# A change to a kernel

A Trainium2 kernel in Tile for eight cores. Each change is traced through the code before it is run; then its result is given, and at the end why.

## The inputs

From the reference program:

~~~python
kernel_name = 'mk_seq_preln_d1_jaxref_r8_99ad74'
_drawn_inputs = setup_float32
def setup_float32(seed: int=0):
    np.random.seed(seed)
    _w = jnp.asarray
    def _L0_attn_setup():
        import jax, jax.numpy as jnp
        import numpy as np
        import math
        HIDDEN = 512
        NUM_HEADS = 32
        HEAD_DIM = HIDDEN // NUM_HEADS
        SCALE = 1.0 / HEAD_DIM
        def _alibi_slopes(n_heads: int) -> np.ndarray:
            cp2 = 2 ** math.floor(math.log2(n_heads))
            base = 2 ** (-2 ** (-(math.log2(cp2) - 3)))
            slopes = base ** np.arange(1, cp2 + 1, dtype=np.float32)
            if cp2 != n_heads:
                extra_base = 2 ** (-2 ** (-(math.log2(2 * cp2) - 3)))
                n_rem = min(cp2, n_heads - cp2)
                extra = extra_base ** np.arange(1, 1 + 2 * n_rem, 2, dtype=np.float32)
                slopes = np.concatenate([slopes, extra])
            return slopes.astype(np.float32)
        key = jax.random.key(0)
        k1, k2, k3, k4, k5 = jax.random.split(key, 5)
        B, S = (2, 256)
        return {'hidden_states': jax.random.normal(k1, (B, S, HIDDEN), dtype=jnp.float32), 'w_attn': jax.random.normal(k2, (HIDDEN, 3 * HIDDEN), dtype=jnp.float32) * 0.02, 'b_attn': jnp.zeros((3 * HIDDEN,), dtype=jnp.float32), 'w_proj': jax.random.normal(k3, (HIDDEN, HIDDEN), dtype=jnp.float32) * 0.02, 'b_proj': jnp.zeros((HIDDEN,), dtype=jnp.float32)}
    _L0_attn_in = _L0_attn_setup()
    def _L0_ffn_setup():
        import jax, jax.numpy as jnp
        import numpy as np
        HIDDEN = 512
        INTER = 1376
        key = jax.random.key(0)
        k0, k1, k2, k3 = jax.random.split(key, 4)
        scale_h = 1.0 / np.sqrt(HIDDEN)
        scale_i = 1.0 / np.sqrt(INTER)
        return {'x': jax.random.normal(k0, (4, 32, HIDDEN), dtype=jnp.float32), 'w_gate': jax.random.normal(k1, (INTER, HIDDEN), dtype=jnp.float32) * scale_h, 'w_up': jax.random.normal(k2, (INTER, HIDDEN), dtype=jnp.float32) * scale_h, 'w_down': jax.random.normal(k3, (HIDDEN, INTER), dtype=jnp.float32) * scale_i}
    _L0_ffn_in = _L0_ffn_setup()
    _d = {'L0_attn_hidden_states': _L0_attn_in['hidden_states'], 'L0_attn_w_attn': _L0_attn_in['w_attn'], 'L0_attn_b_attn': _L0_attn_in['b_attn'], 'L0_attn_w_proj': _L0_attn_in['w_proj'], 'L0_attn_b_proj': _L0_attn_in['b_proj'], 'L0_ffn_w_gate': _L0_ffn_in['w_gate'], 'L0_ffn_w_up': _L0_ffn_in['w_up'], 'L0_ffn_w_down': _L0_ffn_in['w_down']}
    _x0 = _d['L0_attn_hidden_states']
    _d['L0_attn_hidden_states'] = jax.random.normal(jax.random.fold_in(jax.random.key(0), 1), (4, 512, 512), dtype=_x0.dtype)
    del _x0
    return _d
def setup_float32(seed=0):
    import zlib
    import numpy as np
    out = dict(_drawn_inputs(seed))
    spreads = {'L0_attn_b_attn': (0.0, 0.1), 'L0_attn_b_proj': (0.0, 0.1)}
    factors = {}
    for name, (base, spread) in spreads.items():
        noise = np.random.default_rng([zlib.crc32(name.encode()), seed]).standard_normal(out[name].shape)
        drawn = base * np.exp(spread * noise) if base else spread * noise
        out[name] = jnp.asarray(drawn.astype(out[name].dtype))
    for name, factor in factors.items():
        out[name] = (out[name] * factor).astype(out[name].dtype)
    return out
def setup_inputs():
    return {k: jnp.asarray(v).astype(jnp.bfloat16) for k, v in setup_float32(0).items()}
~~~

## The kernel

This version passes the check below. Parts that the changes do not touch are left out, as marked.

~~~python
import numpy as np
import ml_dtypes
import concourse.bass as bass
import concourse.tile as tile
from concourse import mybir
from concourse.kernels.custom_comms.operand import get_peer_info
from concourse.libnrt import PhysicalAddress, logical_to_physical_core_id
F32 = mybir.dt.float32
BF16 = mybir.dt.bfloat16
ACT = mybir.ActivationFunctionType
ALU = mybir.AluOpType
PSUM = bass.MemoryType.PSUM
ENG = mybir.EngineType
S, H, NH, HD, P = 512, 512, 32, 16, 128
NL = 16
NIT = 11
VC = 17
LIMIT = 15.0
WIDE = 12
EPS = 1e-5
GROUP = [list(range(8))]
UNITS = (
# ... lines 23 to 25 left out
def input_shard_spec():
    batch = ("core_a", "core_b")
    return {
        "L0_attn_hidden_states": (batch, None, None),
        "L0_ffn_w_gate": (None, batch),
        "L0_ffn_w_up": (None, batch),
        "L0_ffn_w_down": (batch, None),
    }
def _slopes():
    return ((2.0 ** (-0.25)) ** np.arange(1, NH + 1, dtype=np.float64)).reshape(2, 1, NL)
def _decay_table():
    sl = _slopes()
    p = np.arange(P).reshape(1, P, 1)
    lift = np.maximum(0.0, 127.0 * sl - 43.0)
    tab = np.zeros((2, P, 5, NL))
    tab[:, :, 0, :] = np.exp(sl * (p - 127) + lift)
    for d in range(1, 4):
        tab[:, :, d, :] = np.exp(-128.0 * d * sl)
    tab[:, :, 4, :] = sl
    return tab.astype(np.float32)
def _rel_table():
    q = np.arange(S).reshape(S, 1)
    k = np.arange(S).reshape(1, S)
    rel = np.where(k <= q, (k - q).astype(np.float64), -1e30)
    return rel.reshape(4, P, S).astype(np.float32)
# ... lines 51 to 58 left out
    rows = np.arange(P)
# ... lines 60 to 65 left out
def _head_blocks():
    m = np.zeros((P, 8), dtype=np.float32)
    for p in range(P):
        m[p, p // 16] = 1.0 / 16.0
    return m.astype(ml_dtypes.bfloat16)
def _head_masks():
    m = np.zeros((P, 2), dtype=np.float32)
    for p in range(P):
        m[p, (p // 16) % 2] = 1.0 / 16.0
    return m
def vidx(d, kt):
    return (0, 4, 7, 9)[d] + kt
def peer(arm, rank):
    dst = PhysicalAddress.from_phys(
        logical_to_physical_core_id(arm.logical - arm.logical % 8 + rank, 0), node_id=arm.pa.node_id
    )
    info = get_peer_info(arm.pa, dst)
    return {"pid": info.peer_pid, "routing_id": info.peer_routing_id, "dma_engine_mask": info.peer_dma_mask}
def lanes(arm, rank):
    return bin(peer(arm, rank)["dma_engine_mask"]).count("1")
def kernel(tc, ins, outs):
# ... lines 87 to 100 left out
    with (
        tc.tile_pool(name="const", bufs=1) as cp,
        tc.tile_pool(name="work", bufs=2) as wp,
        tc.tile_pool(name="prob", bufs=20) as pp,
        tc.tile_pool(name="psc", bufs=2, space=PSUM) as psc,
        tc.tile_pool(name="psa", bufs=2, space=PSUM) as psa,
        tc.tile_pool(name="psv", bufs=2, space=PSUM) as psv,
    ):
        xt = cp.tile([P, 4, H], BF16, name="xt")
        xv = x[0].rearrange("(t p) h -> t p h", p=P)
        for t in range(4):
            (nc.sync if t % 2 == 0 else nc.scalar).dma_start(out=xt[:, t, :], in_=xv[t])
        ident = cp.tile([P, P], BF16, name="ident")
        nc.scalar.dma_start(out=ident[:], in_=ident_d[:])
        mhalf = cp.tile([P, 2], F32, name="mhalf")
        nc.vector.memset(mhalf[:], -0.5)
        scr = cp.tile([P, 2], F32, name="scr")
        nc.scalar.activation(out=scr[:], in_=mhalf[:], func=ACT.Exp)
        par = nc.sync.snap(nc.sync.partition_id() % 2)
        wq = cp.tile([P, 4, 3, 2 * P], BF16, name="wq")
        wq_v = w_attn.rearrange("(k p) (j two c) -> two p k j c", p=P, j=3, two=2)
        wg_n = cp.tile([P, 6, P], BF16, name="wg_n")
        wu_n = cp.tile([P, 6, P], BF16, name="wu_n")
        wd_n = cp.tile([P, 768], BF16, name="wd_n")
        brow = cp.tile([1, 6, P], BF16, name="brow")
        wtab = cp.tile([P, 5, NL], F32, name="wtab")
# ... lines 127 to 136 left out
        hm = cp.tile([P, 2], F32, name="hm")
# ... lines 138 to 143 left out
        xres = cp.tile([P, 2, H], BF16, name="xres")
# ... lines 145 to 147 left out
        wpj = cp.tile([P, 4, H], BF16, name="wpj")
        nc.sync.dma_start(out=wpj[:], in_=w_proj.rearrange("(k p) h -> p k h", p=P))
        bpr = cp.tile([1, H], BF16, name="bpr")
        nc.sync.dma_start(out=bpr[:], in_=b_proj[:].unsqueeze(0))
        km = cp.tile([P, 2, 4, S], BF16, name="km")
        warm = cp.tile([P, 512], BF16, name="warm")
        nc.vector.memset(warm[:], 0.0)
        nc.gpsimd.memset(km[:, 1].bitcast(F32), 0.0)
        one = cp.tile([1, P], BF16, name="one")
        nc.vector.memset(one[:], 1.0)
        nc.vector.memset(km[:, 0].bitcast(F32), 0.0)
        vp = cp.tile([P, 10, NL, VC], BF16, name="vp")
        blk = cp.tile([P, 8], BF16, name="blk")
        nc.sync.dma_start(out=blk[:], in_=blk_d[:])
        wgt = cp.tile([P, 8, 768], BF16, name="wgt")
        wud = cp.tile([P, 8, 1536], BF16, name="wud")
        xatt = [cp.tile([P, 2, 2, P], BF16, name=f"xatt{c}") for c in range(2)]
        yall = [cp.tile([P, 8, H], BF16, name="yall0")] + [cp.tile([P, 8, H // 2], BF16, name=f"yall1{h}") for h in range(2)]
        att = [cp.tile([P, 2, 2, P], BF16, name=f"att{c}") for c in range(2)]
        for t in yall[1:]:
            nc.gpsimd.memset(t[:].bitcast(F32), 0.0)
        def stoke(n):
            wu = psa.tile([P, 512], F32, name="wu", tag="acc")
            for _ in range(n):
                nc.tensor.matmul(wu[:], lhsT=warm[:, 0:P], rhs=warm[:], start=True, stop=True)
        stoke(11)
        xnT = cp.tile([P, 4, S], BF16, name="xnT")
        xst = cp.tile([P, 3, 6], F32, name="xst")
        xmv = cp.tile([P, 4, 2], F32, name="xmv")
        xsl = cp.tile([P, 8], F32, name="xsl")
        xrs = [cp.tile([P, 2], F32, name=f"xrs{u}") for u in range(2)]
        def mv_x(tt):
            return xsl[:, 0:2] if tt == 1 else xmv[:, tt, :]
        def stats_x(tt):
            st = xst[:, tt, :] if tt < 3 else xsl[:, 0:6]
            nc.vector.bn_stats(out=st, in_=xt[:, tt, :])
            nc.vector.bn_aggr(out=mv_x(tt), in_=st)
            u, t = divmod(tt, 2)
            nc.vector.tensor_scalar_add(out=xrs[u][:, t : t + 1], in0=mv_x(tt)[:, 1:2], scalar1=EPS)
        def rstd_x(u):
            nc.gpsimd.tensor_tensor(out=xrs[u][:], in0=xrs[u][:], in1=mhalf[:], op=ALU.pow)
        xn_of = {}
        def norm_x(tt):
            u, t = divmod(tt, 2)
            xn = wp.tile([P, H], BF16, name="xn", tag="xn", bufs=4)
            nc.vector.tensor_scalar(
                out=xn[:], in0=xt[:, tt, :], scalar1=mv_x(tt)[:, 0:1], scalar2=xrs[u][:, t : t + 1], op0=ALU.subtract,
                op1=ALU.mult,
            )
            xn_of[tt] = xn
        def transpose_x(tt, pool, tag):
            xn = xn_of[tt]
            pt = pool.tile([P, 4, P], BF16, name="pt", tag=tag)
            for k in range(4):
                nc.tensor.transpose(pt[:, k, :], xn[:, k * P : (k + 1) * P], ident[:])
            (nc.vector.tensor_copy if tt == 0 else nc.scalar.copy)(out=xnT[:, :, tt * P : (tt + 1) * P], in_=pt[:])
        qm = cp.tile([P, 2, 2, S], BF16, name="qm")
        kT = cp.tile([P, 2, S], BF16, name="kT")
        peak = cp.tile([P, 2, 2, 2], F32, name="peak")
        def spread(i, put):
            for g in range(4):
                rows = slice(32 * g, 32 * g + 32)
                put(km[rows, i, g, :], rows, i)
        bcol = cp.tile([P, 8], F32, name="bcol")
        def bias_columns():
            pb = psa.tile([P, 6], F32, name="pbc", tag="acc")
            for n in range(6):
                nc.tensor.matmul(pb[:, n : n + 1], lhsT=brow[0:1, n, :], rhs=one[:, 0:1], start=True, stop=True)
            nc.scalar.copy(out=bcol[:, 0:6], in_=pb[:])
            nc.scalar.activation(out=bcol[:, 6:8], in_=pb[:, 0:2], func=ACT.Abs)
        def qk_proj(u, i):
            pq = psv.tile([P, 256], F32, name="pq", tag="pv")
            pk = psa.tile([P, 256], F32, name="pk", tag="acc")
            toks = slice(256 * u, 256 * u + 256)
            for j, dst in ((0, pq), (1, pk)):
                for k in range(4):
                    nc.tensor.matmul(
                        dst[:], lhsT=wq[:, k, j, i * P : (i + 1) * P], rhs=xnT[:, k, toks], start=k == 0, stop=k == 3
                    )
            (nc.vector.tensor_copy if (u, i) == (0, 1) else nc.scalar.copy)(out=kT[:, i, toks], in_=pk[:])
            nc.vector.scalar_tensor_tensor(
                out=qm[:, i, :, toks],
                in0=pq[:].unsqueeze(1).to_broadcast([P, 2, 256]),
                scalar=bcol[:, i : i + 1],
                in1=hm[:].unsqueeze(2).to_broadcast([P, 2, 256]),
                op0=ALU.add,
                op1=ALU.mult,
            )
            for j, src in ((0, pq), (1, pk)):
                nc.vector.tensor_reduce(
                    out=peak[:, u, j, i : i + 1], in_=src[:], axis=mybir.AxisListType.X, op=ALU.max,
                    apply_absolute_value=True,
                )
        def bound():
            top = cp.tile([P, 2], F32, name="top")
            prod = cp.tile([P, 2, 2], BF16, name="prod")
            okf = cp.tile([1, 33], F32, name="okf")
            oki = cp.tile([1, 1], mybir.dt.int32, name="oki")
            nc.vector.tensor_tensor(out=top[:], in0=peak[:, 0, 1, :], in1=peak[:, 1, 1, :], op=ALU.max)
            nc.vector.tensor_tensor(
                out=peak[:, :, 0, :], in0=peak[:, :, 0, :], in1=bcol[:, 6:8].unsqueeze(1).to_broadcast([P, 2, 2]),
                op=ALU.add,
            )
            nc.vector.tensor_tensor(
                out=prod[:], in0=peak[:, :, 0, :], in1=top[:].unsqueeze(1).to_broadcast([P, 2, 2]), op=ALU.mult
            )
            pb = psa.tile([1, 32], F32, name="pb", tag="acc")
            for n in range(4):
                nc.tensor.matmul(
                    pb[:, 8 * n : 8 * n + 8], lhsT=prod[:, n // 2, n % 2 : n % 2 + 1], rhs=blk[:], start=True, stop=True
                )
            nc.vector.tensor_scalar(
                out=okf[:, 0:32], in0=pb[:], scalar1=LIMIT, scalar2=1.0, op0=ALU.is_le, op1=ALU.min, accum_out=okf[:, 32:33]
            )
            nc.vector.tensor_copy(out=oki[:], in_=okf[:, 32:33])
            return oki
        def v_proj(kt, pool, tag):
            pv = pool.tile([P, 2 * P], F32, name="pvp", tag=tag)
            for k in range(4):
                nc.tensor.matmul(
                    pv[:], lhsT=xnT[:, k, kt * P : (kt + 1) * P], rhs=wq[:, k, 2, :], start=k == 0, stop=k == 3
                )
            return pv
        def v_store(kt, pv):
            nc.vector.tensor_tensor(
                out=vp[:, vidx(0, kt), :, 0:16],
                in0=pv[:].rearrange("p (h d) -> p h d", h=NL),
                in1=wtab[:, 0, :].unsqueeze(2).to_broadcast([P, NL, 16]),
                op=ALU.mult,
            )
        def v_scale(d, kt):
            nc.gpsimd.tensor_tensor(
                out=vp[:, vidx(d, kt), :, :],
                in0=vp[:, vidx(0, kt), :, :],
                in1=wtab[:, d, :].unsqueeze(2).to_broadcast([P, NL, VC]),
                op=ALU.mult,
            )
        mine = cp.tile([P, 768], BF16, name="mine")
        mined = cp.tile([P, 1536], BF16, name="mined")
        def weight_prep(j, pool, tag):
            src = (wg_n, wu_n, wd_n)[j]
            pt = pool.tile([P, 6, P], BF16, name="wt", tag=tag)
            for m in range(6):
                blk = src[:, m, :] if j < 2 else src[:, m * P : (m + 1) * P]
                nc.tensor.transpose(pt[:, m, :], blk, ident[:])
            return pt
        def weight_copy(j, pt):
            dst = mined[:, (j - 1) * 768 : j * 768] if j > 0 else mine[:]
            nc.vector.tensor_copy(out=dst, in_=pt[:].rearrange("p m q -> p (m q)"))
        def weight_send(cc, dst, src, sem, local):
            inc = cc.remote_dma_broadcast_einops(
                dst[:], src[:], remote_sem=sem, repeat="R p f -> S p R f", local_sem=local
            )
            cc.wait_inc(sem, inc, acquire=[dst[:]])
        def scores(c, kind, i, kt, gp, wide):
            sc = psc.tile([P, 2, 512], F32, name="sc", tag="sc")
            parts = [(i, 2 * c, 2, 0)] if kind == "full" else [(0, kt, 1, 0), (1, kt, 1, 256)]
            for ii, t, n, o in parts:
                for g in range(2):
                    rg = 2 * gp + g
                    cols = slice(kt * P, (kt + 1) * P)
                    rows = slice(0, P) if wide else slice(32 * rg, 32 * rg + 32)
                    nc.tensor.matmul(
                        sc[:, g, o : o + 256 * n],
                        lhsT=km[:, ii, rg, cols] if wide else kT[rows, ii, cols],
                        rhs=qm[rows, ii, :, t * P : (t + n) * P],
                        start=True,
                        stop=True,
                    )
            pt = pp.tile([P, 2, 2, 2, P], BF16, name="pt", tag="pt")
            nc.scalar.activation(out=pt[:].rearrange("p g t h q -> p (g t h q)"), in_=sc[:].rearrange("p g f -> p (g f)"), func=ACT.Exp)
            if kt >= 2 * c:
                dg = pt[:].rearrange("p g h t q -> p (g h) t q")[:, :, 0, :] if kind == "full" else pt[:].rearrange("p g i h q -> p (g i h) q")
                nc.gpsimd.affine_select(
                    out=dg, in_=dg, pattern=[[0, dg.shape[1]], [1, P]], compare_op=ALU.is_ge, fill=0.0, base=0,
                    channel_multiplier=-1,
                )
            return pt
        pvt = {}
        seen = {}
        def attend(c, kind, i, kt, gp, pt):
            total = (2 * c + 1) * 16 + 8
            parts = [(i, 2 * c, 0), (i, 2 * c + 1, 1)] if kind == "full" else [(0, kt, 0), (1, kt, 1)]
            for ii, t, s in parts:
                if (c, ii) not in pvt:
                    pvt[c, ii] = psv.tile([P, 2, 8, VC], F32, name="pv", tag="pv")
                    seen[c, ii] = 0
                for g in range(2):
                    for hh in range(2):
                        h = 2 * (2 * gp + g) + hh
                        n = seen[c, ii] = seen[c, ii] + 1
                        nc.tensor.matmul(
                            pvt[c, ii][:, t - 2 * c, h, :],
                            lhsT=pt[:, g, hh, s, :] if kind == "full" else pt[:, g, s, hh, :],
                            rhs=vp[:, vidx(t - kt, kt), 8 * ii + h, :],
                            start=n == 1,
                            stop=n == total,
                        )
                if seen[c, ii] == total:
                    normalize(c, ii, pvt[c, ii])
        def normalize(c, i, pv):
            rd = wp.tile([P, 2, 8], F32, name="rd", tag="rd")
            nc.vector.reciprocal(out=rd[:], in_=pv[:, :, :, 16])
            nc.vector.tensor_tensor(
                out=att[c][:, :, i, :].rearrange("p t (h d) -> p t h d", d=HD),
                in0=pv[:, :, :, 0:HD],
                in1=rd[:].unsqueeze(3).to_broadcast([P, 2, 8, HD]),
                op=ALU.mult,
            )
        def exchange(cc, c, parts, sem, local):
            n = 0
            for arm in tc.SwitchCoreId([ENG.Pool], n=128):
                r = arm.logical % 8
                pr = r % 2
                to = peer(arm, r ^ 1)
                n = 0
                for i in parts:
                    cc.remote_dma(xatt[c][:, pr, i, :], att[c][:, 1 - pr, i, :], remote_sem=sem, local_sem=local, **to)
                    n += lanes(arm, r ^ 1)
                for i in parts:
                    nc.gpsimd.tensor_copy(out=xatt[c][:, pr, i, :], in_=att[c][:, pr, i, :])
                cc.wait_inc(
                    local, n, acquire_for_writing=[att[c][:, 1 - pr, i, :] for i in parts], block_collective=True
                )
            cc.wait_inc(sem, n, acquire=[xatt[c][:, h, i, :] for h in range(2) for i in parts])
        sent = {}
        def send_out(cc, piece, y, sem, rows, cols, queues):
            sent[piece] = y
            dst = yall[piece]
            src_v = dst[:].rearrange("p (b two) h -> two p b h", two=2)
            dst_v = out[:, rows, cols].rearrange("b (two p) h -> two p b h", two=2)
            def store():
                for two in range(2):
                    queues[two].dma_start(out=dst_v[two], in_=src_v[two])
            for arm in tc.SwitchCoreId([ENG.Pool] + ([ENG.SP] if piece == 0 else []), n=128):
# ... lines 383 to 387 left out
                if r == 0:
                    tot = 0
                    for s in range(8):
# ... lines 391 to 393 left out
                        tot += bin(get_peer_info(pa, arm.pa).peer_dma_mask).count("1")
                    cc.wait_inc(sem, tot, acquire=[dst[:]])
                    if piece == 0:
                        store()
                if piece == 2:
                    for p in (1, 2):
                        cc.wait_inc(
                            cc.sems[12 + p], lanes(arm, 0), acquire_for_writing=[sent[p][:]], block_collective=True
                        )
            if piece > 0:
                store()
        def post(cc, c, pp_, pg_, width):
            pool, tag = pp_
            po = pool.tile([P, 512], F32, name="po", tag=tag)
# ... lines 408 to 410 left out
            attnT = wp.tile([P, 4, P], BF16, name="attnT", tag="attnT")
            for part in ((0, 1),) if c == 0 else ((0,), (1,)):
                n0, nn = 2 * part[0], 2 * len(part)
                pt = pool.tile([P, 4, P], BF16, name="ptp", tag=tag)
# ... lines 415 to 431 left out
            st = wp.tile([P, 6], F32, name="st", tag="stb")
            mv = wp.tile([P, 2], F32, name="mv", tag="mvb")
            rs = wp.tile([P, 1], F32, name="rs", tag="rsb")
            xn = wp.tile([P, H], BF16, name="xn2", tag="xn2")
            x1 = wp.tile([P, H], F32, name="x1", tag="x1")
# ... lines 437 to 444 left out
            pt = pool.tile([P, 4, P], BF16, name="pt2", tag=tag)
            x2T = wp.tile([P, 4, P], BF16, name="x2T", tag="x2T")
# ... lines 447 to 461 left out
            hT = wp.tile([P, NIT, P], BF16, name="hT", tag="hT")
            b0 = 0
            for nb in (2, 2, 2, 2, 2, 1) if c == 0 else (4, 4, 2, 1):
                if c == 1 and nb <= 2:
                    pg = psv.tile([P, 2, 2, P], F32, name="pgs", tag="pv")
                else:
                    pg = pool.tile([P, 2, width, P], F32, name="pg", tag=tag)
# ... lines 469 to 483 left out
                th = wp.tile([P, 4, P], F32, name="th", tag="th")
# ... lines 485 to 493 left out
            for hcol in range(ncol):
                js = 4 // ncol
                pd = psa.tile([P, js, P], F32, name="pd", tag="acc")
                for it in range(NIT):
                    half, m = (0, it) if it < 5 else (1, it - 5)
                    nc.tensor.matmul(
                        pd[:],
                        lhsT=hT[:, it, :],
                        rhs=wud[:].rearrange("p (j two) f -> p j two f", two=2)[
                            :, js * hcol : js * hcol + js, half, 768 + m * P : 768 + m * P + P
                        ],
# ... lines 505 to 509 left out
                y = wp.tile([P, w], BF16, name="y", tag=f"y{c}")
# ... lines 511 to 515 left out
                send_out(
                    cc, piece, y, cc.sems[5 + piece], slice(2 * c * P, (2 * c + 2) * P),
                    slice(hcol * w, hcol * w + w), [nc.sync, nc.scalar if piece == 2 else nc.sync],
                )
        def pump(gen, n):
            for _ in range(n):
                if next(gen, "end") == "end":
                    return
        todo = [(c, *un, gp) for c in range(2) for un in UNITS[c] for gp in range(2)]
        made = []
        done = [0]
        def produce(n):
            for _ in range(n):
                if len(made) < len(todo):
                    made.append(scores(*todo[len(made)], len(made) >= WIDE))
        def consume(n):
            for _ in range(n):
                attend(*todo[done[0]], made[done[0]])
                done[0] += 1
        pv23 = []
        def exact():
            vraw = cp.tile([P, 4, NL, HD], BF16, name="vraw")
            slow = cp.tile([P, 4, NL, VC], BF16, name="slow")
            rw = cp.tile([P, NL], F32, name="rw")
            rel = cp.tile([P, S], F32, name="rel")
            sb = cp.tile([P, S], F32, name="sb")
            pr = cp.tile([P, S], BF16, name="pr")
            prT = cp.tile([P, 4, P], BF16, name="prT")
            qs = cp.tile([P, P], BF16, name="qs")
            ks = cp.tile([P, S], BF16, name="ks")
            vs = cp.tile([P, 4, HD], BF16, name="vs")
            tiny = cp.tile([P, 4], F32, name="tiny")
            nc.vector.memset(slow[:], 1.0)
            for kt in (2, 3):
                nc.vector.tensor_copy(out=vraw[:, kt], in_=pv23[kt - 2][:].rearrange("p (h d) -> p h d", d=HD))
            for kt in range(2):
                nc.vector.reciprocal(out=rw[:], in_=vp[:, vidx(0, kt), :, 16])
                nc.vector.tensor_tensor(
                    out=vraw[:, kt], in0=vp[:, vidx(0, kt), :, 0:HD], in1=rw[:].unsqueeze(2).to_broadcast([P, NL, HD]),
                    op=ALU.mult,
                )
            for i in range(2):
                spread(i, lambda dst, rows, i: nc.vector.tensor_copy(out=dst, in_=kT[rows, i, :]))
            with tc.For_i(0, 4) as t:
                nc.sync.dma_start(out=rel[:], in_=rel_d[bass.ds(t, 1)].squeeze(0))
                with tc.For_i(0, 2) as i, tc.For_i(0, 4) as g, tc.For_i(0, 2) as hh:
                    one = [bass.ds(i, 1), bass.ds(g, 1), bass.ds(hh, 1)]
                    nc.vector.tensor_copy(
                        out=qs[:],
                        in_=qm[:].rearrange("p i h (t q) -> p i h t q", q=P)[:, one[0], one[2], bass.ds(t, 1), :]
                        .squeeze(3).squeeze(2).squeeze(1),
                    )
                    nc.vector.tensor_copy(out=ks[:], in_=km[:, one[0], one[1], :].squeeze(2).squeeze(1))
                    nc.vector.tensor_copy(
                        out=vs[:],
                        in_=vraw[:].rearrange("p k (i g h) d -> p i g h k d", i=2, h=2)[:, one[0], one[1], one[2]]
                        .squeeze(3).squeeze(2).squeeze(1),
                    )
# ... lines 574 to 578 left out
                    ps = psc.tile([P, S], F32, name="xs", tag="sc")
# ... lines 580 to 589 left out
                    px = psc.tile([P, 4, P], BF16, name="px", tag="sc")
                    for kt in range(4):
                        nc.tensor.transpose(px[:, kt, :], pr[:, kt * P : (kt + 1) * P], ident[:])
                    nc.vector.tensor_copy(out=prT[:], in_=px[:])
                    po = psc.tile([P, HD], F32, name="xo", tag="sc")
                    for kt in range(4):
                        nc.tensor.matmul(
                            po[:], lhsT=prT[:, kt, :], rhs=vs[:, kt, :], start=kt == 0, stop=kt == 3
                        )
                    nc.vector.reciprocal(out=tiny[:, 2:3], in_=tiny[:, 1:2])
                    nc.vector.tensor_scalar(
                        out=slow[:].rearrange("p t (i g h) d -> p t i g h d", i=2, h=2)[
                            :, bass.ds(t, 1), one[0], one[1], one[2], 0:HD
                        ].squeeze(4).squeeze(3).squeeze(2).squeeze(1),
                        in0=po[:], scalar1=tiny[:, 2:3], scalar2=None, op0=ALU.mult,
                    )
            nc.sync.dma_start(out=kT[:].rearrange("p i (t k) -> p i t k", t=4), in_=kcode_d[:])
            nc.sync.dma_start(out=qm[:].rearrange("p i h (t q) -> p i h t q", q=P), in_=qcode_d[:])
            nc.vector.memset(vp[:, 4:10], 0.0)
            nc.vector.memset(wtab[:, 1:4, :], 0.0)
            nc.vector.memset(wtab[:, 0, :], 1.0)
            for kt in (2, 3):
                nc.vector.tensor_copy(
                    out=pv23[kt - 2][:].rearrange("p (h d) -> p h d", d=HD), in_=slow[:, kt, :, 0:HD]
                )
            nc.vector.memset(mined[:], 0.0)
            nc.vector.tensor_copy(out=vp[:, 0:4], in_=slow[:])
            for t in range(2):
                for i in range(2):
                    nc.vector.tensor_copy(
                        out=att[0][:, t, i, :].rearrange("p (h d) -> p h d", d=HD), in_=slow[:, t, 8 * i : 8 * i + 8, 0:HD]
                    )
            for (c, kind, i, kt, gp), pt in list(zip(todo, made))[done[0] :]:
                nc.vector.memset(pt[:], 0.0)
                if kt >= 2 * c:
                    for s in range(1 if kind == "full" else 2):
                        for g in range(2):
                            nc.vector.tensor_copy(
                                out=pt[:, g, :, s, :] if kind == "full" else pt[:, g, s], in_=ident[:].unsqueeze(1).to_broadcast([P, 2, P])
                            )
        with tc.collective(
            replica_groups=GROUP,
            shared_outs=[wgt[:], wud[:], xatt[0][:], xatt[1][:]] + [t[:] for t in yall],
            sems=15,
        ) as cc:
            for tt in range(2):
                stats_x(tt)
            rstd_x(0)
            stats_x(2)
            for tt in range(2):
                norm_x(tt)
            stats_x(3)
            rstd_x(1)
            nc.gpsimd.tensor_copy(
                out=vp[:, 0:4, :, 16], in_=wtab[:, 0, :].unsqueeze(1).to_broadcast([P, 4, NL])
            )
            for t in range(2):
                transpose_x(t, psc, "sc")
                stoke(1)
            bias_columns()
            qk_proj(0, 0)
            produce(2)
            qk_proj(0, 1)
            produce(1)
            for t in range(2, 4):
                norm_x(t)
            weight_copy(0, weight_prep(0, psv, "pv"))
            weight_send(cc, wgt, mine, cc.sems[0], cc.sems[8])
            produce(1)
            v_store(0, v_proj(0, psa, "acc"))
            v_scale(1, 0)
            produce(1)
            v_store(1, v_proj(1, psa, "acc"))
            for t in range(2, 4):
                transpose_x(t, psa, "acc")
            produce(1)
            qk_proj(1, 0)
            produce(1)
            qk_proj(1, 1)
            produce(1)
            with tc.high_priority():
                oki = bound()
            consume(4)
            produce(1)
            consume(2)
            for d, kt in ((2, 0), (1, 1), (3, 0), (2, 1)):
                v_scale(d, kt)
            pv23.append(v_proj(2, psa, "acc"))
            produce(1)
            pv23.append(v_proj(3, psa, "acc"))
            wt = [weight_prep(j, psv, "pv") for j in (1, 2)]
            safe = nc.values_load(oki[0:1, 0:1], min_val=0, max_val=1)
            with tc.If(safe == 0):
                exact()
            exchange(cc, 0, [0, 1], cc.sems[2], cc.sems[10])
            first = post(cc, 0, (psa, "acc"), (psa, "acc"), 2)
            last = post(cc, 1, (psv, "pv"), (psc, "sc"), 4)
            produce(2)
            for j in (1, 2):
                weight_copy(j, wt[j - 1])
            weight_send(cc, wud, mined, cc.sems[1], cc.sems[9])
            v_store(2, pv23[0])
            v_store(3, pv23[1])
            v_scale(1, 2)
            for i in range(2):
                spread(i, lambda dst, rows, i: nc.vector.tensor_copy(out=dst, in_=kT[rows, i, :]))
            for n in (1, 1, 0, 1, 1, 1, 1, 1):
                consume(1)
                produce(1)
                pump(first, n)
            exchange(cc, 1, [0], cc.sems[3], cc.sems[11])
            for n in (2, 2, 2, 2, 1, 0):
                produce(1)
                consume(1)
                pump(first, n)
            with tc.high_priority():
                pump(last, 1)
            exchange(cc, 1, [1], cc.sems[4], cc.sems[12])
            for s, src in enumerate((mine, mined)):
                cc.wait_inc(
                    cc.sems[8 + s], nc.gpsimd.remote_dma_broadcast_local_sem_inc,
                    acquire_for_writing=[src[:]], block_collective=True,
                )
            nc.gpsimd.memset(wud[0:32].rearrange("p (j two) f -> p j two f", two=2)[:, :, 1, 768:896], 0.0)
            with tc.high_priority():
                pump(last, 1)
            pump(first, 3)
            with tc.high_priority():
                pump(last, 1)
            pump(first, 3)
            with tc.high_priority():
                pump(last, 1)
            pump(first, 1000)
            pump(last, 1000)
~~~

## The check

Each version is built for the chip and then run in the instruction-level simulator with its race detector on. The run must end, and the outputs must be finite and agree with the reference within bounds. A version can fail by a data race, a semaphore race, a deadlock, NaN or inf, wrong values, a read of memory that it has not written, or a refusal by the build. The simulator fills memory that was never written with NaN and refuses most reads of bytes that still belong to an earlier tile. Tile gives a tile its slot at its first write; tiles of one tag take their slots in the order in which the code first writes them, while other ready work may be reordered; a deadlock over slots is found when the kernel is built. The race detector takes semaphore waits and drains, with what follows from them, as order. Queue order serves between TensorE's matmuls and transposes, except in the row-tile case below; on another engine it does not order a compute instruction's write after an earlier compute instruction's read, whatever the distance. It also counts as data races, when nothing orders them, two engines on one PSUM bank and 32-partition quadrant, reads included; two matmuls from different row tiles of one tiling mode into one bank and quadrant; and two Pool instructions in which different Q7 cores both read or both write the same 16 partitions, the cores being counted from each operand's start partition. A wait on an engine's compute instruction covers its earlier compute instructions. Most reads of SBUF or PSUM bytes last written under another tensor's name are refused, padding included.

## Change 1, to the kernel above

~~~diff
--- before.py
+++ after.py
@@ -170,20 +170,15 @@
             wu = psa.tile([P, 512], F32, name="wu", tag="acc")
             for _ in range(n):
                 nc.tensor.matmul(wu[:], lhsT=warm[:, 0:P], rhs=warm[:], start=True, stop=True)
-        stoke(11)
         xnT = cp.tile([P, 4, S], BF16, name="xnT")
-        xst = cp.tile([P, 3, 6], F32, name="xst")
+        xst = cp.tile([P, 4, 6], F32, name="xst")
         xmv = cp.tile([P, 4, 2], F32, name="xmv")
-        xsl = cp.tile([P, 8], F32, name="xsl")
         xrs = [cp.tile([P, 2], F32, name=f"xrs{u}") for u in range(2)]
-        def mv_x(tt):
-            return xsl[:, 0:2] if tt == 1 else xmv[:, tt, :]
         def stats_x(tt):
-            st = xst[:, tt, :] if tt < 3 else xsl[:, 0:6]
-            nc.vector.bn_stats(out=st, in_=xt[:, tt, :])
-            nc.vector.bn_aggr(out=mv_x(tt), in_=st)
+            nc.vector.bn_stats(out=xst[:, tt, :], in_=xt[:, tt, :])
+            nc.vector.bn_aggr(out=xmv[:, tt, :], in_=xst[:, tt, :])
             u, t = divmod(tt, 2)
-            nc.vector.tensor_scalar_add(out=xrs[u][:, t : t + 1], in0=mv_x(tt)[:, 1:2], scalar1=EPS)
+            nc.vector.tensor_scalar_add(out=xrs[u][:, t : t + 1], in0=xmv[:, tt, 1:2], scalar1=EPS)
         def rstd_x(u):
             nc.gpsimd.tensor_tensor(out=xrs[u][:], in0=xrs[u][:], in1=mhalf[:], op=ALU.pow)
         xn_of = {}
@@ -191,16 +186,21 @@
             u, t = divmod(tt, 2)
             xn = wp.tile([P, H], BF16, name="xn", tag="xn", bufs=4)
             nc.vector.tensor_scalar(
-                out=xn[:], in0=xt[:, tt, :], scalar1=mv_x(tt)[:, 0:1], scalar2=xrs[u][:, t : t + 1], op0=ALU.subtract,
+                out=xn[:], in0=xt[:, tt, :], scalar1=xmv[:, tt, 0:1], scalar2=xrs[u][:, t : t + 1], op0=ALU.subtract,
                 op1=ALU.mult,
             )
             xn_of[tt] = xn
-        def transpose_x(tt, pool, tag):
-            xn = xn_of[tt]
-            pt = pool.tile([P, 4, P], BF16, name="pt", tag=tag)
-            for k in range(4):
-                nc.tensor.transpose(pt[:, k, :], xn[:, k * P : (k + 1) * P], ident[:])
-            (nc.vector.tensor_copy if tt == 0 else nc.scalar.copy)(out=xnT[:, :, tt * P : (tt + 1) * P], in_=pt[:])
+        def transpose_x(tts, pool, tag):
+            pt = pool.tile([P, len(tts), 4, P], BF16, name="pt", tag=tag)
+            for n, tt in enumerate(tts):
+                for k in range(4):
+                    nc.tensor.transpose(pt[:, n, k, :], xn_of[tt][:, k * P : (k + 1) * P], ident[:])
+            return pt
+        def transpose_copy(tts, pt, put):
+            put(
+                out=xnT[:, :, tts[0] * P : (tts[-1] + 1) * P].rearrange("p k (t q) -> p t k q", q=P),
+                in_=pt[:],
+            )
         qm = cp.tile([P, 2, 2, S], BF16, name="qm")
         kT = cp.tile([P, 2, S], BF16, name="kT")
         peak = cp.tile([P, 2, 2, 2], F32, name="peak")
@@ -215,29 +215,35 @@
                 nc.tensor.matmul(pb[:, n : n + 1], lhsT=brow[0:1, n, :], rhs=one[:, 0:1], start=True, stop=True)
             nc.scalar.copy(out=bcol[:, 0:6], in_=pb[:])
             nc.scalar.activation(out=bcol[:, 6:8], in_=pb[:, 0:2], func=ACT.Abs)
-        def qk_proj(u, i):
-            pq = psv.tile([P, 256], F32, name="pq", tag="pv")
-            pk = psa.tile([P, 256], F32, name="pk", tag="acc")
+        acc = {}
+        def proj(j, u, i):
+            dst = acc[j, u, i] = (psv, psa)[j].tile([P, 256], F32, name="pqk", tag=("pv", "acc")[j])
             toks = slice(256 * u, 256 * u + 256)
-            for j, dst in ((0, pq), (1, pk)):
-                for k in range(4):
-                    nc.tensor.matmul(
-                        dst[:], lhsT=wq[:, k, j, i * P : (i + 1) * P], rhs=xnT[:, k, toks], start=k == 0, stop=k == 3
-                    )
-            (nc.vector.tensor_copy if (u, i) == (0, 1) else nc.scalar.copy)(out=kT[:, i, toks], in_=pk[:])
+            for k in range(4):
+                nc.tensor.matmul(
+                    dst[:], lhsT=wq[:, k, j, i * P : (i + 1) * P], rhs=xnT[:, k, toks], start=k == 0, stop=k == 3
+                )
+        def k_store(u, i):
+            nc.scalar.copy(out=kT[:, i, 256 * u : 256 * u + 256], in_=acc[1, u, i][:])
+        def q_store(u, i):
+            pq = acc[0, u, i]
             nc.vector.scalar_tensor_tensor(
-                out=qm[:, i, :, toks],
+                out=qm[:, i, :, 256 * u : 256 * u + 256],
                 in0=pq[:].unsqueeze(1).to_broadcast([P, 2, 256]),
                 scalar=bcol[:, i : i + 1],
                 in1=hm[:].unsqueeze(2).to_broadcast([P, 2, 256]),
                 op0=ALU.add,
                 op1=ALU.mult,
             )
-            for j, src in ((0, pq), (1, pk)):
-                nc.vector.tensor_reduce(
-                    out=peak[:, u, j, i : i + 1], in_=src[:], axis=mybir.AxisListType.X, op=ALU.max,
-                    apply_absolute_value=True,
-                )
+            nc.vector.tensor_reduce(
+                out=peak[:, u, 0, i : i + 1], in_=pq[:], axis=mybir.AxisListType.X, op=ALU.max,
+                apply_absolute_value=True,
+            )
+        def k_peak(u):
+            nc.vector.tensor_reduce(
+                out=peak[:, u, 1, :], in_=kT[:, :, 256 * u : 256 * u + 256], axis=mybir.AxisListType.X, op=ALU.max,
+                apply_absolute_value=True,
+            )
         def bound():
             top = cp.tile([P, 2], F32, name="top")
             prod = cp.tile([P, 2, 2], BF16, name="prod")
@@ -314,6 +320,8 @@
                         start=True,
                         stop=True,
                     )
+            return sc
+        def prob(c, kind, i, kt, gp, sc):
             pt = pp.tile([P, 2, 2, 2, P], BF16, name="pt", tag="pt")
             nc.scalar.activation(out=pt[:].rearrange("p g t h q -> p (g t h q)"), in_=sc[:].rearrange("p g f -> p (g f)"), func=ACT.Exp)
             if kt >= 2 * c:
@@ -522,17 +530,18 @@
                 if next(gen, "end") == "end":
                     return
         todo = [(c, *un, gp) for c in range(2) for un in UNITS[c] for gp in range(2)]
-        made = []
+        made, raw = [], []
         done = [0]
-        def produce(n):
+        def sc(n=1):
             for _ in range(n):
-                if len(made) < len(todo):
-                    made.append(scores(*todo[len(made)], len(made) >= WIDE))
-        def consume(n):
+                raw.append(scores(*todo[len(raw)], len(raw) >= WIDE))
+        def ex(n=1):
+            for _ in range(n):
+                made.append(prob(*todo[len(made)], raw[len(made)]))
+        def at(n=1):
             for _ in range(n):
                 attend(*todo[done[0]], made[done[0]])
                 done[0] += 1
-        pv23 = []
         def exact():
             vraw = cp.tile([P, 4, NL, HD], BF16, name="vraw")
             slow = cp.tile([P, 4, NL, VC], BF16, name="slow")
@@ -547,7 +556,12 @@
             tiny = cp.tile([P, 4], F32, name="tiny")
             nc.vector.memset(slow[:], 1.0)
             for kt in (2, 3):
-                nc.vector.tensor_copy(out=vraw[:, kt], in_=pv23[kt - 2][:].rearrange("p (h d) -> p h d", d=HD))
+                pv = psc.tile([P, 2 * P], F32, name="xv", tag="sc")
+                for k in range(4):
+                    nc.tensor.matmul(
+                        pv[:], lhsT=xnT[:, k, kt * P : (kt + 1) * P], rhs=wq[:, k, 2, :], start=k == 0, stop=k == 3
+                    )
+                nc.vector.tensor_copy(out=vraw[:, kt], in_=pv[:].rearrange("p (h d) -> p h d", d=HD))
             for kt in range(2):
                 nc.vector.reciprocal(out=rw[:], in_=vp[:, vidx(0, kt), :, 16])
                 nc.vector.tensor_tensor(
@@ -608,11 +622,12 @@
             nc.vector.memset(vp[:, 4:10], 0.0)
             nc.vector.memset(wtab[:, 1:4, :], 0.0)
             nc.vector.memset(wtab[:, 0, :], 1.0)
+            nc.vector.memset(xnT[:, :, 256:512], 0.0)
             for kt in (2, 3):
+                nc.vector.tensor_copy(out=xnT[:, kt - 2, kt * P : (kt + 1) * P], in_=ident[:])
                 nc.vector.tensor_copy(
-                    out=pv23[kt - 2][:].rearrange("p (h d) -> p h d", d=HD), in_=slow[:, kt, :, 0:HD]
-                )
-            nc.vector.memset(mined[:], 0.0)
+                    out=wq[:, kt - 2, 2, :].rearrange("p (h d) -> p h d", d=HD), in_=slow[:, kt, :, 0:HD]
+                )
             nc.vector.tensor_copy(out=vp[:, 0:4], in_=slow[:])
             for t in range(2):
                 for i in range(2):
@@ -632,92 +647,133 @@
             shared_outs=[wgt[:], wud[:], xatt[0][:], xatt[1][:]] + [t[:] for t in yall],
             sems=15,
         ) as cc:
-            for tt in range(2):
-                stats_x(tt)
-            rstd_x(0)
-            stats_x(2)
-            for tt in range(2):
-                norm_x(tt)
-            stats_x(3)
-            rstd_x(1)
-            nc.gpsimd.tensor_copy(
-                out=vp[:, 0:4, :, 16], in_=wtab[:, 0, :].unsqueeze(1).to_broadcast([P, 4, NL])
-            )
-            for t in range(2):
-                transpose_x(t, psc, "sc")
-                stoke(1)
-            bias_columns()
-            qk_proj(0, 0)
-            produce(2)
-            qk_proj(0, 1)
-            produce(1)
-            for t in range(2, 4):
-                norm_x(t)
-            weight_copy(0, weight_prep(0, psv, "pv"))
-            weight_send(cc, wgt, mine, cc.sems[0], cc.sems[8])
-            produce(1)
-            v_store(0, v_proj(0, psa, "acc"))
-            v_scale(1, 0)
-            produce(1)
-            v_store(1, v_proj(1, psa, "acc"))
-            for t in range(2, 4):
-                transpose_x(t, psa, "acc")
-            produce(1)
-            qk_proj(1, 0)
-            produce(1)
-            qk_proj(1, 1)
-            produce(1)
-            with tc.high_priority():
+            with tc.manual_schedule(engines={ENG.PE, ENG.Activation, ENG.DVE, ENG.Pool}):
+                vcopy, scopy = nc.vector.tensor_copy, nc.scalar.copy
+                for tt in range(2):
+                    stats_x(tt)
+                rstd_x(0)
+                stats_x(2)
+                for tt in range(2):
+                    norm_x(tt)
+                stoke(11)
+                p0 = transpose_x([0], psc, "sc")
+                p1 = transpose_x([1], psc, "sc")
+                transpose_copy([0], p0, vcopy)
+                transpose_copy([1], p1, scopy)
+                stats_x(3)
+                rstd_x(1)
+                nc.gpsimd.tensor_copy(
+                    out=vp[:, 0:4, :, 16], in_=wtab[:, 0, :].unsqueeze(1).to_broadcast([P, 4, NL])
+                )
+                bias_columns()
+                proj(1, 0, 0)
+                proj(0, 0, 0)
+                k_store(0, 0)
+                q_store(0, 0)
+                proj(1, 0, 1)
+                proj(0, 0, 1)
+                sc(2)
+                k_store(0, 1)
+                ex(2)
+                for tt in range(2, 4):
+                    norm_x(tt)
+                q_store(0, 1)
+                wt = weight_prep(0, psa, "acc")
+                p2 = transpose_x([2, 3], psa, "acc")
+                transpose_copy([2, 3], p2, vcopy)
+                sc()
+                weight_copy(0, wt)
+                weight_send(cc, wgt, mine, cc.sems[0], cc.sems[8])
+                k_peak(0)
+                ex()
+                proj(1, 1, 0)
+                sc()
+                ex()
+                proj(0, 1, 0)
+                k_store(1, 0)
+                q_store(1, 0)
+                sc()
+                ex()
+                pv = v_proj(0, psa, "acc")
+                v_store(0, pv)
+                v_scale(1, 0)
+                sc()
+                ex()
+                proj(1, 1, 1)
+                k_store(1, 1)
+                proj(0, 1, 1)
+                q_store(1, 1)
+                sc()
+                k_peak(1)
+                ex()
                 oki = bound()
-            consume(4)
-            produce(1)
-            consume(2)
-            for d, kt in ((2, 0), (1, 1), (3, 0), (2, 1)):
-                v_scale(d, kt)
-            pv23.append(v_proj(2, psa, "acc"))
-            produce(1)
-            pv23.append(v_proj(3, psa, "acc"))
-            wt = [weight_prep(j, psv, "pv") for j in (1, 2)]
-            safe = nc.values_load(oki[0:1, 0:1], min_val=0, max_val=1)
-            with tc.If(safe == 0):
-                exact()
-            exchange(cc, 0, [0, 1], cc.sems[2], cc.sems[10])
-            first = post(cc, 0, (psa, "acc"), (psa, "acc"), 2)
-            last = post(cc, 1, (psv, "pv"), (psc, "sc"), 4)
-            produce(2)
-            for j in (1, 2):
-                weight_copy(j, wt[j - 1])
-            weight_send(cc, wud, mined, cc.sems[1], cc.sems[9])
-            v_store(2, pv23[0])
-            v_store(3, pv23[1])
-            v_scale(1, 2)
-            for i in range(2):
-                spread(i, lambda dst, rows, i: nc.vector.tensor_copy(out=dst, in_=kT[rows, i, :]))
-            for n in (1, 1, 0, 1, 1, 1, 1, 1):
-                consume(1)
-                produce(1)
-                pump(first, n)
-            exchange(cc, 1, [0], cc.sems[3], cc.sems[11])
-            for n in (2, 2, 2, 2, 1, 0):
-                produce(1)
-                consume(1)
-                pump(first, n)
-            with tc.high_priority():
+                pv = v_proj(1, psa, "acc")
+                v_store(1, pv)
+                at(4)
+                sc()
+                ex()
+                at(2)
+                safe = nc.values_load(oki[0:1, 0:1], min_val=0, max_val=1)
+                with tc.If(safe == 0):
+                    exact()
+                exchange(cc, 0, [0, 1], cc.sems[2], cc.sems[10])
+                first = post(cc, 0, (psa, "acc"), (psa, "acc"), 2)
+                last = post(cc, 1, (psv, "pv"), (psc, "sc"), 4)
+                sc()
+                ex()
+                wt1 = weight_prep(1, psa, "acc")
+                weight_copy(1, wt1)
+                for d, kt in ((2, 0), (3, 0)):
+                    v_scale(d, kt)
+                sc()
+                ex()
+                pv = v_proj(2, psa, "acc")
+                v_store(2, pv)
+                at(1)
+                sc()
+                ex()
+                pv = v_proj(3, psa, "acc")
+                v_store(3, pv)
+                wt2 = weight_prep(2, psa, "acc")
+                weight_copy(2, wt2)
+                weight_send(cc, wud, mined, cc.sems[1], cc.sems[9])
+                for d, kt in ((1, 1), (2, 1), (1, 2)):
+                    v_scale(d, kt)
+                at(1)
+                sc()
+                ex()
+                for i in range(2):
+                    spread(i, lambda dst, rows, i: nc.vector.tensor_copy(out=dst, in_=kT[rows, i, :]))
+                pump(first, 1)
+                at(1)
+                sc()
+                ex()
+                at(1)
+                pump(first, 1)
+                for n in (0, 0, 1, 1, 1, 1, 0):
+                    sc()
+                    ex()
+                    at(1)
+                    pump(first, n)
+                    if done[0] == 14:
+                        exchange(cc, 1, [0], cc.sems[3], cc.sems[11])
+                pump(first, 1)
+                at(2)
+                pump(first, 1)
+                at(1)
+                exchange(cc, 1, [1], cc.sems[4], cc.sems[12])
+                for j, src in enumerate((mine, mined)):
+                    cc.wait_inc(
+                        cc.sems[8 + j], nc.gpsimd.remote_dma_broadcast_local_sem_inc,
+                        acquire_for_writing=[src[:]], block_collective=True,
+                    )
+                nc.gpsimd.memset(wud[0:32].rearrange("p (j two) f -> p j two f", two=2)[:, :, 1, 768:896], 0.0)
                 pump(last, 1)
-            exchange(cc, 1, [1], cc.sems[4], cc.sems[12])
-            for s, src in enumerate((mine, mined)):
-                cc.wait_inc(
-                    cc.sems[8 + s], nc.gpsimd.remote_dma_broadcast_local_sem_inc,
-                    acquire_for_writing=[src[:]], block_collective=True,
-                )
-            nc.gpsimd.memset(wud[0:32].rearrange("p (j two) f -> p j two f", two=2)[:, :, 1, 768:896], 0.0)
-            with tc.high_priority():
+                pump(first, 4)
                 pump(last, 1)
-            pump(first, 3)
-            with tc.high_priority():
+                pump(first, 4)
                 pump(last, 1)
-            pump(first, 3)
-            with tc.high_priority():
+                pump(first, 4)
                 pump(last, 1)
-            pump(first, 1000)
-            pump(last, 1000)
+                pump(first, 1000)
+                pump(last, 1000)
~~~

### Trace

1. The hunks, in order.
 - Stats: `xst` grows to four slots of 6, `xsl` and `mv_x` go, and `xmv[:, tt, :]` serves every tile. The early `stoke(11)` moves.
 - `transpose_x` takes a list and returns `pt`; `transpose_copy` writes `xnT`.
 - `qk_proj` splits into `proj` (psv "pv" or psa "acc"), `k_store`, `q_store` and `k_peak`. The last reads bf16 `kT` instead of PSUM.
 - `scores` returns the PSUM tile `sc`; `prob` does the Exp and mask. `produce`/`consume` become `sc`/`ex`/`at` with a list `raw`.
 - `exact` recomputes V of tiles 2 and 3 in psc "sc". It leaves its result in `xnT`/`wq`, and its memset of `mined` is removed.
 - The body runs under `tc.manual_schedule` for PE, Activation, DVE and Pool, reordered; the `high_priority` blocks go.

2. Stats and transposes. Is anything in `xmv` or `xst` read unwritten? `stats_x(0..3)` writes slots 0..3 before `norm_x` of the same tile; `stats_x(3)` and `rstd_x(1)` stand before `norm_x(2)`. `p2` is 2·4·128·2 = 2048 bytes, exactly one bank. The copy's shapes are [P,2,4,128] on both sides, k and t being swapped by the rearrange. For `[0]` the shape is [P,1,4,128]. VectorE and ScalarE may read bf16 PSUM. Closed.

3. The psa "acc" slots (two) in code order: `wu` 0, `pbc` 1, K(0,0) 0, K(0,1) 1, `wt` 0, `p2` 1, K(1,0) 1, `v_proj(0)` 0, then K(1,1), `pb` and `v_proj(1)`. With engines now in fixed order, does a writer wait for a reader that is stuck behind it?
 - K(0,1) needs both ScalarE reads of `pbc`, which precede `k_store(0, 0)`.
 - `wt` needs `k_store(0, 0)`; `p2` needs `k_store(0, 1)`, which waits only on the earlier `proj(1, 0, 1)`.
 - K(1,0) needs the copy of `p2`; `v_proj(0)` needs `weight_copy(0, wt)`. On DVE the former stands first, and neither needs K(1,0).
 - K(1,1) needs `k_store(1, 0)`, behind Exp 3 on ScalarE, whose scores are earlier on PE. `pb` needs `v_store(0, pv)`; `v_proj(1)` needs `k_store(1, 1)`.
 Every reader is earlier in the code with earlier inputs, so no cycle.

4. psv: Q(0,0) 0, Q(0,1) 1, Q(1,0) 0, Q(1,1) 1, then `pvt[0,0]`, `pvt[0,1]`, `pvt[1,0]`, `pvt[1,1]`. Q tiles are released by the two DVE reads in `q_store`, the c=0 pair by `normalize`, the last at the sixth `at`. `pump(last, 1)` comes after all twenty `at`, so its tiles follow the second `normalize`. psc: `p0`, `p1`, then score n needs Exp n-2. The first scores are `sc(2)`, then `ex(2)`, afterwards one each; never three raw tiles are open. psc is two slots of 4 KiB, so the total stays 4+2+2 = 8 banks.

5. The counts. `sc`: 2, then 3, 4, 5, 6, 7 before `bound`, 8 before the `If`, 9 and 10 around `wt1`, 11, 12, then `spread`, 13, and seven in the loop: 20. `ex` matches. `at`: 4, 6, 7, 8, 9, 10, loop to 17, 19, 20. The list holds 20: c=0 needs totals of 24 per half, that is 6 items; c=1 needs 56, that is 14. The missing length guard is therefore not needed. Score index 12, the first with `len(raw) >= WIDE`, follows `spread`, so `km` is filled.

6. Are the scores' inputs stored first? `sc(2)` stands before `q_store(0, 1)`, so indices 0 and 1 must be i=0. The removed order had `produce(2)` between `qk_proj(0, 0)` and `qk_proj(0, 1)`, which the passing version could do only with i=0. Index 2 follows `k_store(0, 1)` and `q_store(0, 1)`. Index 6, the first of c=1, follows all projections.

7. V inputs. `at(4)` needs V0, its d=1 copy and V1: `v_store(0, pv)`, `v_scale(1, 0)`, `v_store(1, pv)`. Indices 4 and 5 need V0 and its d=1 copy, stored above. Index 6 is consumed after `v_scale` (2,0) and (3,0) only, while (1,1), (2,1), (1,2) come later. Would a first unit of kt=1 read unwritten `vp[:, 5]`? `UNITS` is left out; kt=0 first is the natural order, and from index 7 all scaled copies exist. This stays a small uncertainty.

8. `exchange(cc, 1, [0], ...)` at `done[0] == 14`: the removed code also consumed 6+8 = 14 before it, so `normalize(1, 0)` is issued. The second exchange comes after 20, as before.

9. Pool in fixed order. `weight_send` contains `cc.wait_inc(sem, inc, ...)`; if this blocks Pool, the affine selects and `v_scale(1, 0)` sit behind it. Can cores wait on each other? Each core's send needs its `weight_copy(0, wt)`, which needs nothing from another core. The exchanges likewise send before they wait. Rank 0's wait for piece 0 is near the end of `first`, after eight `pump(first, ...)` steps and both exchanges at least, since `first` survived sixteen pumps earlier. No cross-core cycle shows.

10. Weight waits. The local waits on sems 8 and 9 and the memset of `wud[0:32]` now come after 8 pumps of `first` instead of 16, so no earlier `pd` read appears. Does the memset still follow the arrival of `wud`? `weight_send(cc, wud, ...)` and its `acquire=[dst[:]]` stand above it.

11. PSUM conflicts. K is now read by ScalarE alone and Q by DVE alone; one bank per tile. Does the queue order on PE cover the row-tiled scores? The two `g` use different banks, and both parts of a pair unit use the same `rg`. Between uses of a slot lies an Exp wait. In the accumulators, `start=n == 1` clears the bank once; the Trainium skill's PSUM page says later matmuls then overwrite clear columns and add to set ones, and the order of attends is unchanged.

12. `k_peak`: [P,2,256] reduces to `peak[:, u, 1, :]`, [P,2]; `bound` follows `k_peak(1)`. Rounding to bf16 barely moves a guard at 15.

13. `exact` (partly left out): `xnT` zeroed with identity at k = kt-2, and `wq[:, kt-2, 2, :]` holding `slow`, make `v_proj(kt)` return `slow[:, kt]`; `wtab[:, 0]` is one. At that point `made[6:8]` get identities; later scores use the codes. `mined` is fully written by `weight_copy` 1 and 2 afterwards, so its removed memset is not missed.

14. Names: `sc` is a local in `scores`, a parameter in `prob`, a function outside; no clash. No printed line still calls `produce`, `pv23` or `mv_x`; the hidden parts of `post` cannot be checked. How `manual_schedule` treats `tc.If` is not stated.

15. No fault found on the printed lines. The riskiest change is fixed order with two-slot PSUM tags, closed by step 3's readers all standing earlier; next is index 6's V copies, closed by `for d, kt in ((2, 0), (3, 0))` if kt=0 is first. The forecast is a pass, with deadlock as the main alternative.

Verdict before the run: it passes the check (chance of passing: 75 in 100).

### Result

The version passed the check.

## Why change 1 passed

A near version read memory that it had not written, or went out of bounds:

~~~text
concourse.bass_interp.WorkerFailure: Worker process crashed during simulation: 3 (exit code 1), 4 (exit code 1), 5 (exit code 1), 6 (exit code 1)
Worker 3 raised RuntimeError: Attempt to read data for sbuf tensor att1_166 (id: 33) accessed memory that's uninitialized
(The other workers' errors are in this exception's `raised`, and on stderr.)
~~~

From that version to this one:

~~~diff
--- before.py
+++ after.py
@@ -756,7 +756,8 @@
                     at(1)
                     pump(first, n)
-                exchange(cc, 1, [0], cc.sems[3], cc.sems[11])
+                    if done[0] == 14:
+                        exchange(cc, 1, [0], cc.sems[3], cc.sems[11])
                 pump(first, 1)
-                at(1)
+                at(2)
                 pump(first, 1)
                 at(1)
~~~

The easiest place to break is the hand-counted run of `at` calls. `normalize(c, ii, ...)` is emitted only when `seen[c, ii] == total`, which is (2·1+1)·16+8 = 56 for c=1. A full item adds 8 and a pair item 4, so c=0 takes 6 items, c=1 takes 14, and all 20 must be attended.

Here the calls reach 4, 6, 7, 8, 9 and 10, then 17 after the seven loop trips, 19 by `at(2)` and 20 by the last `at(1)`. So `normalize(1, 1, ...)` writes `att[1][:, :, 1, :]` before `exchange(cc, 1, [1], cc.sems[4], cc.sems[12])` reads it.

The near version had `at(1)` where `at(2)` stands, so it stopped at 19. With a full item of half 1 missing, its count stayed at 48 and nothing wrote that half. The message names `att1_166` as uninitialized in worker 3. The reader is likely the exchange's `cc.remote_dma` or its Pool `tensor_copy`; the instruction is not named.

Moving the first exchange under `if done[0] == 14:` is not what cured this: at 17 half 0 was already complete. The rule comes from the code; the message confirms the unwritten read.

On a chip. No chip run of this version is shown, and a pass in the simulator leaves that open.

The trace in hindsight. The forecast was right. Step 5 decided it: its `at` count ends at 20, with totals 24 and 56, exactly what the near version missed by one. Step 8 ties the first exchange to 14 attends, as in the removed code.

Step 13 is false in one detail, which does not touch the verdict: `made[6:8]` do not get identities. Both items are of c=1, and `if kt >= 2 * c:` writes identities only from kt=2 on; with kt=0, the only first unit whose V copies are stored when index 6 is attended, they stay at the zeros of `nc.vector.memset(pt[:], 0.0)`.

Step 3's list ends at `v_proj(1)`, so "Every reader is earlier" is untested for `wt1`, tiles 2 and 3, `wt2` and the tiles of `post`. Step 7 rested on `UNITS`, left out. Step 9's "`first` survived sixteen pumps" is a guess, since `pump` returns silently on an exhausted generator, and its Pool worry falls away because a default `cc.wait_inc` holds no engine. The pass settles, for the path run, the deadlock doubt and index 6's V copies. Whether the run entered `exact` is not shown.

To carry over. When a guarded or paired pipeline is unrolled by hand, add up the produce and consume calls against the work list, and check that the last item that triggers a result's write is issued before the transfer that reads it.
